# A change to a kernel

A Trainium2 kernel in raw Bass. Each change is traced through the code before it is run; then its result is given, and at the end why.

## The inputs

From the reference program:

~~~python
kernel_name = 'mk_conv_preact_d4_conv_nchw256_r2_aa28fd'
~~~

The reference program's inputs, by name, type and shape:

~~~text
x: float32 [2, 128, 48, 48]
L0_conv_W_cat: float32 [45, 128, 3, 3]
L0_conv_W_scale: float32 [128, 768, 1, 1]
L0_conv_gamma: float32 [128]
L0_conv_beta: float32 [128]
L1_conv_codebook: float32 [8192, 128]
L2_conv_Wk: float32 [1152, 128]
L2_conv_bk: float32 [1152]
L3_conv_off1_w: float32 [18, 128, 3, 3]
L3_conv_off1_b: float32 [18]
L3_conv_dw1: float32 [128, 128, 3, 3]
L3_conv_gn1_s: float32 [128]
L3_conv_gn1_b: float32 [128]
L3_conv_off2_w: float32 [18, 128, 3, 3]
L3_conv_off2_b: float32 [18]
L3_conv_dw2: float32 [128, 128, 3, 3]
L3_conv_gn2_s: float32 [128]
L3_conv_gn2_b: float32 [128]
~~~

## The kernel

This version passes the check below. Parts that the changes do not touch are left out, as marked.

~~~python
from contextlib import ExitStack
import numpy as np
import concourse.bass as bass
from concourse import mybir
P = 128
B, H, W = 2, 48, 48
HW = H * W
N = B * HW
WP = W + 2
HP = H + 2
PADDED = HP * WP
EPS = 1e-5
ROWS = 8
CH = ROWS * W
NCH = H // ROWS
TPC = CH // P
TILES = N // P
DIL = (1, 6, 12, 24, 36)
# ... lines 19 to 26 stand in the diff
PX = 512
NPX = N // PX
ALU = mybir.AluOpType
ACT = mybir.ActivationFunctionType
AX = mybir.AxisListType.X
F32 = mybir.dt.float32
BF16 = mybir.dt.bfloat16
U32 = mybir.dt.uint32
ROUND = float(2 ** 23)
def bc(ap, n):
    return ap.unsqueeze(len(ap.shape)).to_broadcast([*ap.shape, n])
def overlapped(v, half, rows):
    part, row, col = v.ap
    ap = [list(part), [row[0] * (rows - half), 2], [row[0], half], list(col)]
    return bass.AP(tensor=v.tensor, offset=v.offset, ap=ap)
class Tools:
    def __init__(self, nc):
        self.nc, self.n = nc, 0
    def sb(self, ctx, name, shape, dt=F32):
        self.n += 1
        return ctx.enter_context(self.nc.sbuf_tensor(f"{name}_{self.n}", shape, dt))
    def ps(self, ctx, name, shape, dt=F32):
        self.n += 1
        return ctx.enter_context(self.nc.psum_tensor(f"{name}_{self.n}", shape, dt))
    def sem(self, ctx, name):
        self.n += 1
        return ctx.enter_context(self.nc.semaphore(f"{name}_{self.n}"))
# ... lines 54 to 56 left out
    def wait_ge(self, sem, value):
        self.eng.wait_ge(sem, value)
        self.eng.sem_inc(self.spare, 1)
class Chain:
    def __init__(self, eng, sem):
        self.eng, self.sem, self.n = eng, sem, 0
# ... lines 63 to 75 left out
class ImageNorm:
    PS = 2
    def __init__(self, tools, ctx):
        self.stats = tools.sb(ctx, "n_stats", [P, NCH, 6])
# ... lines 80 to 92 left out
    def chained(self, dve, ins):
        self.steps += 1
        ins.then_inc(self.step, 1)
        dve.wait_ge(self.step, self.steps)
    def dve_moments(self, dve, src, wait=lambda q: None):
        for q in range(NCH):
            wait(q)
            last = dve.bn_stats(self.stats[:, q, :], src[:, q * CH:(q + 1) * CH])
        self.chained(dve, last)
        mean, square = self.mv[:, 0:1], self.mv[:, 1:2]
        self.chained(dve, dve.bn_aggr(self.mv[:], self.stats.rearrange("p q s -> p (q s)")))
        self.chained(dve, dve.scalar_tensor_tensor(square, mean, mean, square, ALU.mult, ALU.add))
        dve.sem_inc(self.moments_ready, 1)
    def pe(self, pe, use, gmat, ps):
        pe.wait_ge(self.moments_ready, use + 1)
        pe.matmul(ps, gmat, self.mv[:], start=True, stop=True).then_inc(self.group_ready, 1)
# ... lines 109 to 112 left out
    def dve_group(self, dve, use, ps):
# ... lines 114 to 116 left out
        self.chained(dve, dve.tensor_copy(gg[:], ps))
        self.chained(dve, dve.tensor_tensor(var, mean, mean, ALU.mult))
        self.chained(dve, dve.scalar_tensor_tensor(var, gg[:, 1:2], EPS, var, ALU.add, ALU.subtract))
        dve.sem_inc(self.var_ready, 1)
    def dve_scale(self, dve, use, gn=None):
# ... lines 122 to 124 left out
        self.chained(dve, dve.reciprocal(scale, tmp))
        self.chained(dve, dve.scalar_tensor_tensor(tmp, scale, var, scale, ALU.mult, ALU.mult))
        self.chained(dve, dve.tensor_scalar(tmp, tmp, -0.5, 1.5, ALU.mult, ALU.add))
        if gn is None:
            self.chained(dve, dve.tensor_tensor(scale, scale, tmp, ALU.mult))
            self.chained(dve, dve.scalar_tensor_tensor(shift, mean, -1.0, scale, ALU.mult, ALU.mult))
        else:
            self.chained(dve, dve.scalar_tensor_tensor(scale, scale, gn[:, 0:1], tmp, ALU.mult, ALU.mult))
            self.chained(dve, dve.tensor_tensor(shift, mean, scale, ALU.mult))
            self.chained(dve, dve.tensor_tensor(shift, gn[:, 1:2], shift, ALU.subtract))
        dve.sem_inc(self.affine, 1)
    def dve_affine(self, dve, use, ps, gn=None):
        self.dve_group(dve, use, ps)
        self.dve_scale(dve, use, gn)
class Depthwise:
    PS = ImageNorm.PS + TAPS
    def __init__(self, tools, ctx, a, x, xpad, gm32):
        self.a, self.x, self.xpad, self.gm32 = a, x, xpad, gm32
# ... lines 143 to 151 left out
        self.done = [tools.sem(ctx, "tap_done") for _ in range(B)]
# ... lines 153 to 155 left out
    def pe_norm(self, pe, b, ps):
        self.norm.pe(pe, b, self.gm32, ps[:, 0:2])
    def pe_kernels(self, pe, b, ps):
        pe.wait_ge(self.loaded, 32)
        pe.wait_ge(self.pooled_ready, b + 1)
        for k in range(TAPS):
            mm = pe.matmul(ps[:, 2 + k:3 + k], self.wk[:, k, :], self.pooled[:], start=True, stop=True)
        mm.then_inc(self.kern_ready, 1)
    def act_norm(self, act, b):
        self.norm.act(act, b)
        to = self.xpad[:, b * PADDED:(b + 1) * PADDED].rearrange("p (r w) -> p r w", w=WP)[:, 1:H + 1, 1:W + 1]
        act.activation(to, self.x[:, b, :].rearrange("p (r w) -> p r w", w=W), ACT.Identity,
                       bias=self.norm.shift[:], scale=self.norm.scale[:]).then_inc(self.applied, 1)
    def dve_norm(self, dve, b, ps):
        self.norm.dve_group(dve, b, ps[:, 0:2])
        self.dve_pool(dve, b)
    def dve_pool(self, dve, b):
        norm = self.norm
        norm.dve_scale(dve, b)
        norm.chained(dve, dve.scalar_tensor_tensor(self.pooled[:], norm.mv[:, 0:1], norm.scale[:], norm.shift[:],
                                                   ALU.mult, ALU.add))
        dve.sem_inc(self.pooled_ready, 1)
    def dve_kernels(self, dve, b, ps):
        dve.wait_ge(self.kern_ready, b + 1)
        self.norm.chained(dve, dve.tensor_tensor(self.kern[:], ps[:, 2:2 + TAPS], self.bk[:], ALU.add))
        self.norm.chained(dve, dve.tensor_scalar(self.kern[:], self.kern[:], 0.0, None, ALU.max))
        dve.wait_ge(self.applied, b + 1)
    def tap(self, dve, b, k):
        v = self.xpad[:, b * PADDED:(b + 1) * PADDED].rearrange("p (r w) -> p r w", w=WP)
        v = v[:, k // 3:k // 3 + H, k % 3:k % 3 + W]
        xb = self.x[:, b, :].rearrange("p (r w) -> p r w", w=W)
# ... lines 187 to 189 left out
def begin(nc, tools, x, xpad, gm32, loads):
    with ExitStack() as ctx:
        norm = ImageNorm(tools, ctx)
        ps = tools.ps(ctx, "n_ps", [P, ImageNorm.PS])
        x_in = [tools.sem(ctx, "x_in") for _ in range(B)]
# ... lines 195 to 200 left out
        def _(sp):
            sp.dma_start(x[:, 0, :], loads[0][1][:, 0, :]).then_inc(x_in[0], 16)
            sp.dma_start(gm32, loads[1][1]).then_inc(gm_in, 16)
            sp.dma_start(x[:, 1, :], loads[0][1][:, 1, :]).then_inc(x_in[1], 16)
            for to, array in loads[2:]:
                sp.dma_start(to, array).then_inc(loaded, 16)
            sp.wait_ge(loaded, 16 * len(loads[2:]))
        @block.gpsimd
        def _(pool):
            pool.memset(xpad[:], 0.0).then_inc(zeroed, 1)
        @block.vector
        def _(dve):
            for b in range(B):
# ... lines 214 to 217 left out
                norm.dve_affine(dve, b, ps[:])
        @block.tensor
        def _(pe):
            pe.wait_ge(gm_in, 16)
            for b in range(B):
                norm.pe(pe, b, gm32, ps[:])
        @block.scalar
        def _(act):
            for b in range(B):
                norm.act(act, b)
                act.wait_ge(zeroed, 1)
# ... lines 229 to 247 stand in the diff
        turned = tools.sem(ctx, "turned")
        step = tools.sem(ctx, "soft_step")
        shifted = tools.sem(ctx, "shifted")
        exped = tools.sem(ctx, "exped")
        split_done = tools.sem(ctx, "split_done")
        back = tools.sem(ctx, "turned_back")
        saved = tools.sem(ctx, "weights_saved")
        STEPS = 7
        block = ctx.enter_context(nc.Block())
        @block.gpsimd
        def _(pool):
            beside.pool(pool)
        @block.sync
        def _(sp):
            beside.sp(sp)
        @block.tensor
        def _(pe):
            def conv(r, s):
                pe.wait_ge(g_saved, r + 1)
                for t in range(TAPS):
                    for b in range(B):
                        at = b * PADDED + r * (ROWS * WP) + (t // 3) * WP + t % 3
                        win = xpad[:, bass.ds(at, ROWS * WP)].rearrange("p (r w) -> p r w", w=WP)[:, :, 0:W]
                        mm = pe.matmul(gps[s][b * NGP:(b + 1) * NGP, :], w_guide[:, t, :], win,
                                       start=t == 0, stop=t == TAPS - 1)
                mm.then_inc(conv_done, 1)
            def turn(r, s):
                pe.wait_ge(g_saved, SLOTS + r + 1)
                pe.wait_ge(shifted, r + 1)
                for t in range(TPC):
                    mm = pe.transpose(gtp[s][:, t * P:(t + 1) * P], gsb[:, s, t * P:(t + 1) * P], ident)
                mm.then_inc(turned, 1)
            def turn_back(r, s):
                pe.wait_ge(split_done, 1 + r + 1)
# ... lines 282 to 291 stand in the diff
                conv(r, r)
            pe.wait_ge(cast, 1)
            for r in range(NCH):
                turn(r, r % SLOTS)
                if r:
                    turn_back(r - 1, (r - 1) % SLOTS)
                if r + SLOTS < NCH:
                    conv(r + SLOTS, r % SLOTS)
            turn_back(NCH - 1, (NCH - 1) % SLOTS)
        @block.scalar
        def _(act):
            def save(r, s):
                act.wait_ge(conv_done, r + 1)
                act.wait_ge(turned, r + 1)
                act.copy(gsb[:, s, :], gps[s]).then_inc(g_saved, 1)
            def exp(r, s):
                act.wait_ge(shifted, SLOTS + r + 1)
# ... lines 309 to 318 stand in the diff
                save(r, r)
            for r in range(NCH):
                exp(r, r % SLOTS)
                if r:
# ... lines 323 to 335 stand in the diff
            for r in range(NCH):
                s = r % SLOTS
                def chained(n, ins):
                    ins.then_inc(step, 1)
                    dve.wait_ge(step, STEPS * r + n)
                dve.wait_ge(turned, SLOTS + r + 1)
                dve.wait_ge(shifted, SLOTS + r)
                g = gtp[s].rearrange("p (m c) -> p m c", m=M)[:, :, 0:NG].rearrange("p m (n k) -> p m n k", k=TAPS)
                chained(1, dve.tensor_reduce(mx[:], g, AX, ALU.max))
                dve.tensor_tensor(e[:, s].rearrange("p (m n) k -> p m n k", m=M), g,
                                  bc(mx.rearrange("p (m n) -> p m n", m=M), TAPS), ALU.subtract).then_inc(shifted, 1)
                dve.wait_ge(exped, r + 1)
                chained(2, dve.tensor_reduce(den[:], e[:, s], AX, ALU.add))
                chained(3, dve.reciprocal(den[:], den[:]))
                dve.wait_ge(split_done, 1 + r)
# ... lines 351 to 361 stand in the diff
    ops = []
    for q in range(H // (2 * ROWS)):
        for i, d in enumerate(DIL):
            taps = []
            for k in range(TAPS):
                dy, dx = (k // 3 - 1) * d, (k % 3 - 1) * d
                r0, r1 = max(2 * ROWS * q, -dy), min(2 * ROWS * (q + 1), H - dy)
                c0, c1 = max(0, -dx), min(W, W - dx)
                if r1 <= r0 or c1 <= c0:
                    continue
                n = r1 - r0
                halves = 1 if n * (c1 - c0) <= 512 else 2
                half = -(-n // halves)
                taps.append(dict(q=q, i=i, k=k, dy=dy, dx=dx, r0=r0, n=n, half=half, halves=halves,
                                 c0=c0, c1=c1, way="pe"))
            if i < POOLED:
                taps.sort(key=lambda o: o["k"] != TAPS // 2)
                whole = [o for o in taps[1:] if o["half"] * o["halves"] == o["n"]]
# ... lines 380 to 384 left out
            ops += taps
    return ops
def pieces(o):
    out = []
    for h in range(o["halves"]):
        start = o["r0"] + (o["n"] - o["half"]) * h
        at = start if h == 0 else o["r0"] + o["half"]
        while at < start + o["half"]:
            to = min(start + o["half"], (at // ROWS + 1) * ROWS)
            out.append((h, at - start, to - at, at, at // ROWS % 2))
            at = to
# ... lines 396 to 402 stand in the diff
    ways = {way: [n for n, o in enumerate(ops) if o["way"] == way] for way in ("acc", "pool", "pe")}
    of_way = {n: m for ns in ways.values() for m, n in enumerate(ns)}
    n_acc, n_pool, n_pe = (len(ways[way]) for way in ("acc", "pool", "pe"))
    STATS_AT = 12
    ends = [max(n for n, o in enumerate(ops) if o["q"] == q) for q in range(CHUNKS)]
    adds = [[n] if o["way"] == "pe" else [] for n, o in enumerate(ops)]
    for n in ways["acc"]:
        q, i = ops[n]["q"], ops[n]["i"]
        at = max(m for m, o in enumerate(ops) if o["q"] == q and o["i"] == i + 1)
        adds[at if i + 1 < POOLED else ends[q]].append(n)
    with ExitStack() as ctx:
        spread = [tools.ps(ctx, "spread", [P, 2, 512]) for _ in range(SPREADS)]
        yps = tools.ps(ctx, "y_ps", [P, 2, 512])
        buf = {way: [tools.sb(ctx, f"prod_{way}", [P, 2 * ROWS * W]) for _ in range(slots)]
# ... lines 417 to 423 left out
        y_free = tools.sem(ctx, "y_free")
        pe_spare = tools.sem(ctx, "pe_spare")
        block = ctx.enter_context(nc.Block())
        def product(n):
            slots = buf[ops[n]["way"]]
            return slots[of_way[n] % len(slots)]
        @block.tensor
        def _(pe):
# ... lines 432 to 453 stand in the diff
                def add_op(n, last):
                    o, m = ops[n], of_way[n]
                    cols = o["c1"] - o["c0"]
                    if o["way"] == "acc":
                        m_last = max(of_way[j] for j in ways["pool"] if (ops[j]["q"], ops[j]["i"]) == (o["q"], o["i"]))
                        pe.wait_ge(pooled, POOLS + b * n_pool + m_last + 1)
                    else:
                        pe.wait_ge(prod_ready, SPREADS + b * M + n + 1)
                    for h, hr, rows, row, bank in pieces(o):
                        src = product(n)[:, (h * o["half"] + hr) * cols:(h * o["half"] + hr + rows) * cols]
                        dst = yps[:, bank, 0:CH].rearrange("p (r w) -> p r w", w=W)[
                            :, row % ROWS:row % ROWS + rows, o["c0"]:o["c1"]]
                        mm = pe.matmul(dst, w_scale[:, o["i"] + 1, :], src.rearrange("p (r w) -> p r w", r=rows),
                                       start=False, stop=last, skip_group_check=True)
                    mm.then_inc(acc_free if o["way"] == "acc" else direct_free, 1)
# ... lines 469 to 471 left out
                for n in range(M):
                    if n + LAG < M:
                        spread_op(n + LAG)
                    q = ops[n]["q"]
# ... lines 476 to 484 left out
        def _(dve):
            dve.sem_inc(prod_ready, SPREADS)
            free = {"acc": (acc_free, ACCS, n_acc), "pool": (pooled, POOLS, n_pool), "pe": (direct_free, DIRECTS, n_pe)}
            with dve.Fori(0, B) as b:
                for n, o in enumerate(ops):
                    sem, slots, count = free[o["way"]]
                    dve.wait_ge(sem, slots + b * count + last_use(of_way[n], count, slots) + 1)
                    dve.wait_ge(spread_ready, b * M + n + 1)
                    half, halves, cols = o["half"], o["halves"], o["c1"] - o["c0"]
                    v = xpad[:, bass.ds(b * PADDED + (o["r0"] + o["dy"] + 1) * WP, o["n"] * WP)]
                    v = v.rearrange("p (r w) -> p r w", w=WP)[:, :, o["c0"] + o["dx"] + 1:o["c1"] + o["dx"] + 1]
                    to = product(n)[:, 0:halves * half * cols]
                    w = spread[n % SPREADS]
                    if halves == 1:
                        to = to.rearrange("p (r w) -> p r w", r=half)
                        w = w[:, 0, 0:half * cols].rearrange("p (r w) -> p r w", r=half)
                    else:
                        to = to.rearrange("p (h r w) -> p h r w", h=2, r=half)
                        w = w[:, :, 0:half * cols].rearrange("p h (r w) -> p h r w", r=half)
                        v = overlapped(v, half, o["n"])
                    dve.tensor_tensor(to, w, v, ALU.mult).then_inc(prod_ready, 1)
                    if o["q"] and n == ends[o["q"] - 1] + STATS_AT:
                        dve.wait_ge(y_free, 1 + b * CHUNKS + o["q"])
                        for j in range(2):
                            at = b * NCH + 2 * (o["q"] - 1) + j
                            dve.bn_stats(stats.rearrange("p q s -> p (q s)")[:, bass.ds(at * 6, 6)],
                                         y[:, bass.ds(at * CH, CH)])
        @block.sync
        def _(sp):
            beside.sp(sp)
        @block.gpsimd
        def _(pool):
            pool.sem_inc(pooled, POOLS)
            with pool.Fori(0, B) as b:
                acc = None
                for n, o in enumerate(ops):
                    if o["way"] == "acc":
                        acc = product(n).rearrange("p (r w) -> p r w", w=W)
                    if o["way"] != "pool":
                        continue
                    pool.wait_ge(prod_ready, SPREADS + b * M + n + 1)
                    pool.wait_ge(pooled, POOLS + b * n_pool + of_way[n])
                    row, cols = o["r0"] - 2 * ROWS * o["q"], o["c1"] - o["c0"]
                    to = acc[:, row:row + o["n"], o["c0"]:o["c1"]]
                    v = product(n)[:, 0:o["n"] * cols].rearrange("p (r w) -> p r w", w=cols)
                    pool.tensor_tensor(to, to, v, ALU.add).then_inc(pooled, 1)
        @block.scalar
        def _(act):
            act.sem_inc(y_free, 1)
            beside.act(act)
            with act.Fori(0, B) as b:
                for q in range(CHUNKS):
# ... lines 537 to 565 stand in the diff
        mv = tools.sb(ctx, "bn_mv", [P, 2])
        tmp = tools.sb(ctx, "bn_tmp", [P, 1])
        s = tools.sb(ctx, "bn_scale", [P, 1])
        t = tools.sb(ctx, "bn_shift", [P, 1])
        step = tools.sem(ctx, "bn_step")
        var_ready = tools.sem(ctx, "bn_var_ready")
        rooted = tools.sem(ctx, "bn_rooted")
        affine = tools.sem(ctx, "bn_affine")
        y_normed = tools.sem(ctx, "y_normed")
# ... lines 575 to 578 left out
        def _(dve):
            chain = Chain(dve, step)
            for b in range(B):
                for q in range(NCH - 2, NCH):
                    last = dve.bn_stats(stats[:, b * NCH + q, :], y[:, b * HW + q * CH:b * HW + (q + 1) * CH])
            chain(last)
            chain(dve.bn_aggr(mv[:], stats.rearrange("p q s -> p (q s)")))
            inv_sqrt(dve, chain, mv[:, 1:2], tmp[:], s[:], var_ready, rooted)
            chain(dve.tensor_tensor(s[:], s[:], gb[:, 0:1], ALU.mult))
            chain(dve.tensor_tensor(t[:], mv[:, 0:1], s[:], ALU.mult))
            chain(dve.tensor_tensor(t[:], gb[:, 1:2], t[:], ALU.subtract))
            dve.sem_inc(affine, 1)
            for b in range(B):
# ... lines 592 to 597 left out
                norm.dve_affine(dve, b, ps[:])
            dve.wait_ge(z_ready, 2)
            dve.tensor_tensor(zl[:, 0:HW], z[:, 0:HW], zh[:, 0:HW], ALU.subtract)
        @block.tensor
        def _(pe):
            for b in range(B):
                norm.pe(pe, b, gm32, ps[:])
        @block.scalar
        def _(act):
# ... lines 607 to 618 left out
class CodeSplit:
    SLOTS = 2
    def __init__(self, nc, tools, ctx, a, ch, cl):
        self.a, self.ch, self.cl = a, ch, cl
        self.ct = tools.sb(ctx, "codes_t", [P, self.SLOTS, PER * P])
        self.ct_in = [tools.sem(ctx, "codes_t_in") for _ in range(self.SLOTS)]
        self.high = tools.sem(ctx, "high_ready")
        self.low = tools.sem(ctx, "low_ready")
    def sp(self, sp):
        for g in range(GROUPS):
            s = g % self.SLOTS
            if g >= self.SLOTS:
                sp.wait_ge(self.low, g - self.SLOTS + 1)
            sp.dma_start(self.ct[:, s, :], self.a["codes_t"][:, g, :]).then_inc(self.ct_in[s], 16)
    def pool(self, pool):
        for g in range(GROUPS):
            s = g % self.SLOTS
            pool.wait_ge(self.ct_in[s], 16 * (g // self.SLOTS + 1))
            pool.tensor_copy(self.ch[g], self.ct[:, s, :]).then_inc(self.high, 1)
            pool.wait_ge(self.high, g + 1)
            pool.tensor_tensor(self.cl[g], self.ct[:, s, :], self.ch[g], ALU.subtract).then_inc(self.low, 1)
class CodeNorms:
    SLOTS = 2
    def __init__(self, nc, tools, ctx, a, nc2, half_norms):
        self.a, self.nc2, self.half_norms = a, nc2, half_norms
# ... lines 644 to 646 left out
        self.cn_in = [tools.sem(ctx, "codes_n_in") for _ in range(self.SLOTS)]
# ... lines 648 to 650 left out
    def sp(self, sp):
        for g in range(GROUPS):
# ... lines 653 to 655 left out
            sp.dma_start(self.cn[:, s, :], self.a["codes"][g * P:(g + 1) * P, :]).then_inc(self.cn_in[s], 16)
        sp.wait_ge(self.halved, 2)
        sp.dma_start(self.half_norms.rearrange("(g p) j -> p g j", p=P),
                     self.c2.rearrange("p (g j) -> p g j", g=GROUPS)).then_inc(self.stored, 16)
        sp.wait_ge(self.stored, 16)
    def act(self, act):
# ... lines 662 to 670 left out
        act.mul(self.nc2, self.c2[:], -0.5).then_inc(self.halved, 1)
        act.wait_ge(self.halved, 1)
        act.mul(self.c2[:], self.c2[:], 0.5).then_inc(self.halved, 1)
TABLE_PAD = W + 1
CORNERS = 4
JOBS = 2 * B
ITILES = TILES // B
OFF_COLS, OFF_PARTS = 32, 4
EARLY = -(-HW // PX)
def carve(region, sizes):
    at, out = 0, []
# ... lines 682 to 685 left out
def code_views(region):
    high, low = [], []
    for g in range(GROUPS):
        pair, n = region[:, g // 2 * 2 * PER * P:(g // 2 + 1) * 2 * PER * P], PER * P // 2
        high.append(pair[:, g % 2 * n:(g % 2 + 1) * n].bitcast(BF16))
        low.append(pair[:, (2 + g % 2) * n:(3 + g % 2) * n].bitcast(BF16))
    return high, low
def finale(nc, tools, a, half_norms, x, xpad, ident, gm32, gm8, nc2, depthwise, norm, places, out):
    PXT, STEPS = PX // P, GROUPS // 2
# ... lines 695 to 703 left out
    M = ITILES * TAPS
    LEAD_STORES = 2
# ... lines 706 to 708 left out
    ch, cl = code_views(region_code)
# ... lines 710 to 715 left out
    with ExitStack() as ctx:
# ... lines 717 to 721 left out
        z_late, zt, zq, delta, c0, c1 = carve(region_late, [PX * (NPX - EARLY), PX, PX, PX, PER * P, PER * P])
# ... lines 723 to 726 left out
        half = tools.sb(ctx, "half", [P, PXT, PER])
# ... lines 728 to 731 left out
        pos, low, entry, side, wt0, wt1, ix0, ix1, base, wo0, wo1, off_sum, bo0, bo1, gn0, gn1, osb, xt = carve(
# ... lines 733 to 743 left out
        SLOTS = len(quads)
# ... lines 745 to 772 left out
        cand_in = [tools.sem(ctx, "cand_in") for _ in range(2)]
# ... lines 774 to 793 left out
        quads_in = [tools.sem(ctx, "quads_in") for _ in range(SLOTS)]
# ... lines 795 to 809 left out
        tap_in = [tools.sem(ctx, "tap_in") for _ in range(2)]
# ... lines 811 to 876 left out
        def _(pe):
            def turn(S, h):
                pe.wait_ge(dve_took, BY_DVE * (S + 1) - 1 + h)
                pe.wait_ge(kept, 2 * S + h)
                for u in range(PXT):
                    mm = pe.transpose(turn_ps[:, u, :], run[S % 2][h][:, u * P:(u + 1) * P], ident)
                mm.then_inc(turned, 1)
            def turn_z(n):
                pe.wait_ge(delta_ready, n)
                z = chunk_of(z_early, z_late, n - 1)
                for u in range(PXT):
                    mm = pe.transpose(z_ps[:, u, :], z[:, u * P:(u + 1) * P], ident)
                mm.then_inc(zt_turned, 1)
            def turn_zq(n):
                pe.wait_ge(zq_in, 16 * PXT * n)
                for u in range(PXT):
                    mm = pe.transpose(z_ps[:, u, :], zq[:, u, :], ident)
                mm.then_inc(zq_turned, 1)
            def turn_x(c):
                pe.wait_ge(chunk_ready, NCH)
                pe.wait_ge(x_saved, 1 + c)
                for t in range(TPC):
                    at = (TPC * c + t) * P
                    mm = pe.transpose(xtp[:, t, :], y0[:, at:at + P], ident)
                mm.then_inc(x_turned, 1)
            def offset_conv(j, r, to):
                for t in range(TAPS):
                    g = t % OFF_PARTS
                    mm = pe.matmul(to[g * OFF_COLS:(g + 1) * OFF_COLS, :], w_off[j // B][:, t, :], window(j % B, r, t),
                                   start=t < OFF_PARTS, stop=t + OFF_PARTS >= TAPS)
                mm.then_inc(conv_done, 1)
            def lead_conv():
                pe.wait_ge(loaded, 16 * len(loads))
                pe.wait_ge(relued, 2)
                pe.wait_ge(x_saved, 1 + NCH)
                pe.wait_ge(off_saved, 1)
                offset_conv(0, 0, off_lead)
            def prepare(j, r, part):
                C = chunk_no(j, r)
                if part == "x":
# ... lines 917 to 919 left out
                    for t in range(TPC):
                        mm = pe.transpose(xtp[:, t, :], xc[:, t * P:(t + 1) * P], ident)
                    mm.then_inc(x_turned, 1)
# ... lines 923 to 925 left out
                else:
                    pe.wait_ge(off_saved, C + 2)
                    pe.wait_ge(pos_ready, C + 1)
                    for t in range(TPC):
                        mm = pe.matmul(otp[:, t, 0:2 * TAPS], osb[:, t * P:(t + 1) * P], off_sum,
                                       start=True, stop=True)
                    mm.then_inc(off_turned, 1)
# ... lines 933 to 947 left out
            def step(n, s):
                S = n * STEPS + s
                if S == STEPS:
                    pe.wait_ge(z1_ready, 6)
                for k in range(NPR):
# ... lines 953 to 961 left out
                    high, low_ = chunk_of(zh_early, zh_late, n), chunk_of(zl_early, zl_late, n)
                    pe.matmul(o, ch[g][:, w], high, start=True, stop=False)
                    pe.matmul(o, ch[g][:, w], low_, start=False, stop=False)
                    pe.matmul(o, cl[g][:, w], high, start=False, stop=True).then_inc(score_ready, 1)
# ... lines 966 to 974 left out
            def tile(j, r, u):
                T = tile_no(j, r, u)
                pe.wait_ge(weighted, T + 1)
                for g in range(3):
                    pe.wait_ge(turn_saved, 3 * T + g + 1)
                    for k in range(3):
                        for c in range(CORNERS):
                            mm = pe.matmul(tps[g][:, k * P:(k + 1) * P],
                                           quads[T % SLOTS][:, 3 * g + k, c * P:(c + 1) * P], ident,
                                           start=c == 0, stop=c == CORNERS - 1, is_transpose=True)
                    mm.then_inc(turn_done, 1)
                pe.wait_ge(y_saved, T + 1)
                pe.wait_ge(tap_in[j // B], 16)
                for g in range(3):
                    pe.wait_ge(turn_saved, 3 + 3 * T + g + 1)
                    for k in range(3):
                        mm = pe.matmul(yps, w_tap[j // B][:, 3 * g + k, :], turned_x[g][:, k * P:(k + 1) * P],
                                       start=g + k == 0, stop=g + k == 4)
                    mm.then_inc(mixed, 1)
# ... lines 994 to 1033 left out
        def _(act):
# ... lines 1035 to 1058 left out
            def save_offsets(j, r, ps):
# ... lines 1060 to 1062 left out
                act.activation(osb, ps, ACT.Identity, bias=b_off[j // B]).then_inc(off_saved, 1)
            def save_x(c):
                act.wait_ge(x_turned, c + 2)
                act.copy(xt[:, c * CH:(c + 1) * CH], lead_ps[:, 0:CH]).then_inc(x_saved, 1)
            def lead(n, s, late):
# ... lines 1068 to 1075 left out
                if at == (1, 0, False):
                    norm_.act(act, 0)
                    act.activation(y0[:], x[:, 0, :], ACT.Identity, bias=norm_.shift[:], scale=norm_.scale[:])\
                        .then_inc(chunk_ready, NCH)
# ... lines 1080 to 1090 left out
            def step(n, s):
                S = n * STEPS + s
# ... lines 1093 to 1119 left out
            def prepare(j, r, part):
                C = chunk_no(j, r)
                if part == "x":
# ... lines 1123 to 1126 left out
                    act.copy(xc.rearrange("p (r w) -> p r w", w=W), v).then_inc(chunk_ready, 1)
                    act.wait_ge(x_turned, C + 2)
                    act.wait_ge(stored, stored_by(j - 1))
                    act.copy(xt[:, r * CH:(r + 1) * CH], xtp.rearrange("p t c -> p (t c)")).then_inc(x_saved, 1)
                elif part == "conv":
                    save_offsets(j, r, off_ps)
            def tile(j, r, u):
                T = tile_no(j, r, u)
                for g in range(3):
                    act.wait_ge(turn_done, 3 * TPC + 3 * T + g + 1)
                    act.wait_ge(mixed, 3 * T + g + 1)
                    act.copy(turned_x[g], tps[g]).then_inc(turn_saved, 1)
                act.wait_ge(mixed, 3 + 3 * T + 3)
                act.copy(y[j % B][:, (TPC * r + u) * P:(TPC * r + u + 1) * P], yps).then_inc(y_saved, 1)
# ... lines 1141 to 1180 left out
        def _(dve):
# ... lines 1182 to 1190 left out
            def subtract(n, u):
                dve.wait_ge(summed, PER * (PXT * (n - 1) + u + 1))
                dve.tensor_tensor(fine[:, u, :], fine[:, u, :], half[:, u, :], ALU.subtract).then_inc(sel_step, 1)
# ... lines 1194 to 1210 left out
            def subtract_z(n):
                dve.wait_ge(zq_turned, 1 + n)
                dve.wait_ge(x_added, 1 + 2 * (n - 1))
                dve.tensor_tensor(delta, z_ps.rearrange("p u c -> p (u c)"), chunk_of(z_early, z_late, n - 1),
                                  ALU.subtract).then_inc(delta_ready, 1)
# ... lines 1216 to 1223 left out
            def place(j, r, rows):
                dve.wait_ge(pos_ready, 1 + chunk_no(j, r + rows))
# ... lines 1226 to 1232 left out
                dve.tensor_scalar(index[j % B][:, m], entry[:, m], float(TABLE_PAD), None, ALU.add)\
                    .then_inc(index_ready, rows)
# ... lines 1235 to 1304 left out
            parts = {(0, 12): (find, 0), (0, 14): (place_block, 0), (1, 2): (find, 1), (1, 4): (place_block, 1),
# ... lines 1306 to 1309 left out
            def step(n, s):
                S = n * STEPS + s
# ... lines 1312 to 1343 left out
            def tile(j, r, u):
                T = tile_no(j, r, u)
                n = TAPS * CORNERS
                if u == 0:
                    if T:
                        dve.wait_ge(weighted, T)
                    dve.tensor_copy(wps, weights[j % B][:, r * (TPC * n):(r + 1) * (TPC * n)]).then_inc(wps_ready, 1)
                q4 = quads[T % SLOTS].rearrange("p k (j c) -> p (k j) c", c=P)
                dve.wait_ge(quads_in[T % SLOTS], 16 * TAPS * (T // SLOTS + 1))
                dve.wait_ge(wps_ready, chunk_no(j, r) + 1)
                dve.tensor_tensor(q4, bc(wps[:, u * n:(u + 1) * n], P), q4, ALU.mult).then_inc(weighted, 1)
# ... lines 1355 to 1401 left out
        def _(pool):
            apart = Apart(pool, pool_spare)
            def gather(n, u):
# ... lines 1405 to 1411 left out
                pool.indirect_dma_start(cand[u % 2], None, a["codes"], off).then_inc(cand_in[u % 2], 16)
                pool.indirect_dma_start(half[:, u, :], None, half_norms, off).then_inc(cand_in[u % 2], 16)
# ... lines 1414 to 1420 left out
            def fetch(n, u):
# ... lines 1422 to 1425 left out
                pool.indirect_dma_start(zq[:, u, :], None, a["codes"].rearrange("r (j c) -> (r j) c", c=P),
                                        bass.IndirectOffsetOnAxis(code[:, u:u + 1], 0)).then_inc(zq_in, 16)
            def add(n):
                at = slice((n - 1) * PX, n * PX)
# ... lines 1430 to 1433 left out
            def step(n, s):
                if not n:
                    return
                if n == NPX - 1 and s == 0:
                    apart.wait_ge(stored, stored_by(0))
                    apart.wait_ge(ends_stored, 16 * 2 * JOBS)
                    rows(0)
# ... lines 1441 to 1452 left out
                if s == STEPS - 1:
                    fetch(n, 2)
                    fetch(n, 3)
                    if n == NPX - 1:
                        apart.wait_ge(score_ready, UNITS - NPR)
                        rows(1)
                    add(n)
            def rows(T):
# ... lines 1461 to 1465 left out
                for k in range(TAPS):
                    at = t * TAPS + k
                    pool.indirect_dma_start(quads[T % SLOTS][:, k, :], None, table[j].rearrange("n s c -> n (s c)"),
                                            bass.IndirectOffsetOnAxis(index[j % B][:, at:at + 1], 0))\
                        .then_inc(quads_in[T % SLOTS], 16)
            def first_job():
# ... lines 1472 to 1474 left out
                rows(2)
                gather(NPX, 2)
                gather(NPX, 3)
                rows(3)
                for u in range(PXT):
                    fetch(NPX, u)
                rows(5)
                apart.wait_ge(x_added, 1 + 2 * NPX)
                rows(4)
                for T in range(6, ITILES):
                    rows(T)
# ... lines 1486 to 1489 left out
            halves = ((slice(0, late), slice(HW, HW + late), z_early, zh_early, zl_early),
                      (slice(late, HW), slice(0, HW - late), z_late, zh_late, zl_late))
            for src, at, z, zh, zl in halves:
                pool.tensor_scalar(z[:, at], image[:, src], norm.scale[:], norm.shift[:], ALU.mult, ALU.add)\
                    .then_inc(z1_ready, 1)
            pool.wait_ge(z1_ready, 2)
            for src, at, z, zh, zl in halves:
                pool.tensor_copy(zh[:, at], z[:, at]).then_inc(z1_ready, 1)
            pool.wait_ge(z1_ready, 4)
            for src, at, z, zh, zl in halves:
                pool.tensor_tensor(zl[:, at], z[:, at], zh[:, at], ALU.subtract).then_inc(z1_ready, 1)
            search_steps(step)
            first_job()
            for j in range(1, JOBS):
                apart.wait_ge(stored, stored_by(j))
                for t in range(ITILES):
                    rows(ITILES * j + t)
        @block.sync
        def _(sp):
            depthwise.sp(sp)
            for to, array in loads:
                sp.dma_start(to, array).then_inc(loaded, 16)
# ... lines 1512 to 1517 left out
            def store(j, r, rows):
                flat = table[j].rearrange("n s c -> n (s c)")
                for s in range(CORNERS):
                    at = TABLE_PAD + r * CH - (s // 2 * W + s % 2)
                    to = flat[at:at + rows * CH, s * P:(s + 1) * P].rearrange("(t p) c -> p t c", p=P)
                    v = xt[:, r * CH:(r + rows) * CH]
                    sp.dma_start(to, v.rearrange("p (t c) -> p t c", c=P)).then_inc(stored, 16)
            for h in range(LEAD_STORES):
                rows = NCH // LEAD_STORES
                sp.wait_ge(x_saved, 1 + (h + 1) * rows)
                store(0, h * rows, rows)
# ... lines 1529 to 1532 left out
            for j in range(1, JOBS):
                for r in range(NCH):
# ... lines 1535 to 1542 left out
def program(nc, a, out):
    tools = Tools(nc)
    with ExitStack() as ctx:
        x = tools.sb(ctx, "x", [P, B, HW])
        xpad = tools.sb(ctx, "xpad", [P, B * PADDED + WP])
        ident = tools.sb(ctx, "ident", [P, P])[:]
        gm32 = tools.sb(ctx, "gm32", [P, P])[:]
        gm8 = tools.sb(ctx, "gm8", [P, P])[:]
        depthwise = Depthwise(tools, ctx, a, x, xpad, gm32)
        code_region = tools.sb(ctx, "code_region", [P, 10240])
        lead_region = tools.sb(ctx, "lead_region", [P, 7080])
        nc2 = tools.sb(ctx, "nc2", [P, GROUPS * PER])[:]
        gb = tools.sb(ctx, "gamma_beta", [P, 2])
        stats = tools.sb(ctx, "y_stats", [P, N // CH, 6])
# ... lines 1557 to 1563 stand in the diff
        norm = ImageNorm(tools, ctx)
        z, zh, zl = carve(early_region[:], [PX * EARLY, PX * EARLY // 2, PX * EARLY // 2])
        norm_between(nc, tools, x, y, stats, gb, gm32, norm, z, zh.bitcast(BF16), zl.bitcast(BF16))
        finale(nc, tools, a, half_norms, x, xpad, ident, gm32, gm8, nc2, depthwise, norm,
               (code_region[:], lead_region[:], early_region[:], max_region[:], late_region[:]), out)
def layouts(i):
    f = np.float32
    t = np.ascontiguousarray
    def taps(w):
        return t(w.reshape(w.shape[0], P, TAPS).transpose(1, 2, 0))
    n = np.arange(N).reshape(TILES, P).T % HW
    k = np.arange(TAPS)
    base = np.stack([(n // W)[:, :, None] - 1 + k // 3, (n % W)[:, :, None] - 1 + k % 3], -1)
    base = base.reshape(P, TILES, 2 * TAPS)
    return {
        "x": t(i["x"].reshape(B, P, HW).transpose(1, 0, 2)),
        "w_cat": t(np.pad(taps(i["L0_conv_W_cat"]), ((0, 0), (0, 0), (0, NGP - NG)))),
        "w_scale": t(i["L0_conv_W_scale"].reshape(P, NB + 1, P).transpose(2, 1, 0)),
        "gamma_beta": t(np.stack([i["L0_conv_gamma"], i["L0_conv_beta"]], 1)),
        "codes_t": t(i["L1_conv_codebook"].reshape(GROUPS, P, PER, P).transpose(3, 0, 2, 1))
        .reshape(P, GROUPS, PER * P),
        "codes": i["L1_conv_codebook"].reshape(CODES // PER, PER * P),
        "wk": t(i["L2_conv_Wk"].reshape(P, TAPS, P).transpose(2, 1, 0)),
        "bk": i["L2_conv_bk"].reshape(P, TAPS),
        **{f"w_off{s}": t(np.pad(taps(i[f"L3_conv_off{s}_w"]), ((0, 0), (0, 0), (0, OFF_COLS - 2 * TAPS))))
           for s in (1, 2)},
        **{f"b_off{s}": np.pad(i[f"L3_conv_off{s}_b"], (0, P - 2 * TAPS)).reshape(P, 1) for s in (1, 2)},
        "off_sum": np.tile(np.eye(OFF_COLS, 2 * TAPS, dtype=f), (OFF_PARTS, 1)),
        **{f"w_tap{s}": taps(i[f"L3_conv_dw{s}"]) for s in (1, 2)},
        **{f"gn{s}": t(np.stack([i[f"L3_conv_gn{s}_s"], i[f"L3_conv_gn{s}_b"]], 1)) for s in (1, 2)},
        "base": base.astype(f),
# ... lines 1595 to 1602 stand in the diff
    from concourse.bass_utils import run_bass_kernel_spmd
    arrays = layouts({k: np.asarray(v) for k, v in inputs.items()})
    nc = bacc.Bacc("TRN2", target_bir_lowering=False, num_devices=1)
    a = {k: nc.dram_tensor(f"in_{k}", v.shape, mybir.dt.from_np(v.dtype), kind="ExternalInput").ap()
         for k, v in arrays.items()}
    out = nc.dram_tensor("out", [P, B, HW], F32, kind="ExternalOutput").ap()
    program(nc, a, out)
    r = run_bass_kernel_spmd(nc, [{f"in_{k}": v for k, v in arrays.items()}], core_ids=[0])
    return r.results[0]["out"].transpose(1, 0, 2).reshape(B, P, H, W)
~~~

## The check

Each version is built for the chip and then run in the instruction-level simulator with its race detector on. The run must end, and the outputs must be finite and agree with the reference within bounds. A version can fail by a data race, a semaphore race, a deadlock, NaN or inf, wrong values, a read of memory that it has not written, or a refusal by the build. The simulator fills memory that was never written with NaN and refuses most reads of bytes that still belong to an earlier tile.

## Change 1, to the kernel above

~~~diff
--- before.py
+++ after.py
@@ -19,8 +19,8 @@
 NB = len(DIL)
 TAPS = 9
 NG = NB * TAPS
-NA = 4 * TAPS
 NGP = 64
+ROW = 32
 CODES = 8192
 GROUPS = 8
 PER = CODES // P // GROUPS
@@ -229,19 +229,19 @@
                 to = xpad[:, b * PADDED:(b + 1) * PADDED].rearrange("p (r w) -> p r w", w=WP)
                 act.activation(to[:, 1:H + 1, 1:W + 1], x[:, b, :].rearrange("p (r w) -> p r w", w=W),
                                ACT.Identity, bias=norm.shift[:], scale=norm.scale[:]).then_inc(applied, 1)
-def guidance(nc, tools, xpad, w_guide, ident, ident_b, a_sel, b_sel, wta, wtb, beside):
+def guidance(nc, tools, xpad, w_guide, ident, ident_b, sel, ids, wta, wtb, wta_turned, turned_in, beside):
     SLOTS, M = 2, B * TPC
     with ExitStack() as ctx:
         gps = [tools.ps(ctx, "g_ps", [P, 512])[:, 0:CH] for _ in range(SLOTS)]
         gtp = [tools.ps(ctx, "gt_ps", [P, 512])[:, 0:CH] for _ in range(SLOTS)]
-        wap = [tools.ps(ctx, "wa_ps", [P, 1024], BF16)[0:3 * NA, 0:B * CH] for _ in range(SLOTS)]
-        wbp = [tools.ps(ctx, "wb_ps", [P, 1024], BF16)[0:3 * TAPS, 0:B * CH] for _ in range(SLOTS)]
+        wap = [tools.ps(ctx, "wa_ps", [P, 1024], BF16)[:, 0:B * CH] for _ in range(SLOTS)]
+        wbp = [tools.ps(ctx, "wb_ps", [P, 1024], BF16)[0:ROW, 0:B * CH] for _ in range(SLOTS)]
         gsb = tools.sb(ctx, "g_sb", [P, SLOTS, CH])
         mx = tools.sb(ctx, "g_max", [P, M * NB])
         e = tools.sb(ctx, "g_exp", [P, SLOTS, M * NB, TAPS])
         den = tools.sb(ctx, "g_den", [P, M * NB])
         res = tools.sb(ctx, "g_res", [P, M, NG])
-        w3 = tools.sb(ctx, "w_split", [P, SLOTS, M, NG, 3], BF16)
+        w3 = tools.sb(ctx, "w_split", [P, SLOTS, M, NB, ROW], BF16)
         cast = tools.sem(ctx, "cast")
         conv_done = tools.sem(ctx, "conv_done")
         g_saved = tools.sem(ctx, "g_saved")
@@ -282,10 +282,10 @@
                 pe.wait_ge(saved, r + 1)
                 for b in range(B):
                     for t in range(TPC):
-                        w = w3[:, s, B * t + b].rearrange("p k n -> p (k n)")
+                        w = w3[:, s, B * t + b].rearrange("p i n -> p (i n)")
                         at = slice(b * CH + t * P, b * CH + (t + 1) * P)
-                        pe.transpose(wap[s][:, at], w[:, 0:3 * NA], ident_b)
-                        mm = pe.transpose(wbp[s][:, at], w[:, 3 * NA:3 * NG], ident_b)
+                        pe.transpose(wap[s][:, at], w[:, 0:P], ident_b)
+                        mm = pe.transpose(wbp[s][:, at], w[:, P:P + ROW], ident_b)
                 mm.then_inc(back, 1)
             pe.sem_inc(g_saved, SLOTS)
             for r in range(SLOTS):
@@ -309,10 +309,18 @@
                 act.activation(e[:, s], e[:, s], ACT.Exp).then_inc(exped, 1)
             def keep(r, s):
                 act.wait_ge(back, SLOTS + r + 1)
-                for to, ps in ((wta, wap[s]), (wtb, wbp[s])):
+                for to, ps in ((wta, wap[s]), (wtb[0:ROW, :], wbp[s])):
                     cp = act.copy(to.rearrange("p (b n) -> p b n", b=B)[:, :, r * CH:(r + 1) * CH],
                                   ps.rearrange("p (b n) -> p b n", b=B))
                 cp.then_inc(saved, 1)
+            def turn_rows(r):
+                act.wait_ge(saved, SLOTS + r + 1)
+                cols = slice(r * CH, (r + 1) * CH)
+                half = P // 2
+                for to, src in ((wta_turned[half:P, :], wta[0:half, :]), (wta_turned[0:half, :], wta[half:P, :]),
+                                (wtb[half:half + ROW, :], wtb[0:ROW, :])):
+                    act.dma_start(to.rearrange("p (b n) -> p b n", b=B)[:, :, cols],
+                                  src.rearrange("p (b n) -> p b n", b=B)[:, :, cols]).then_inc(turned_in[r // 2], 16)
             act.sem_inc(turned, SLOTS)
             act.sem_inc(saved, SLOTS)
             for r in range(SLOTS):
@@ -323,13 +331,15 @@
                     keep(r - 1, (r - 1) % SLOTS)
                 if r + SLOTS < NCH:
                     save(r + SLOTS, r % SLOTS)
+                if r:
+                    turn_rows(r - 1)
             keep(NCH - 1, (NCH - 1) % SLOTS)
-            act.wait_ge(saved, SLOTS + NCH)
+            turn_rows(NCH - 1)
         @block.vector
         def _(dve):
             dve.tensor_copy(ident_b, ident).then_inc(cast, 1)
-            for sel, identities in (a_sel, b_sel):
-                dve.tensor_copy(sel[:], bc(identities[:], P)).then_inc(cast, 1)
+            dve.tensor_copy(sel[:], bc(ids[:], P)).then_inc(cast, 1)
+            dve.memset(w3[:], 0.0).then_inc(cast, 1)
             dve.sem_inc(shifted, SLOTS)
             dve.sem_inc(back, SLOTS)
             dve.sem_inc(split_done, 1)
@@ -351,11 +361,15 @@
                 chained(4, dve.tensor_tensor(res.rearrange("p m (n k) -> p (m n) k", k=TAPS), e[:, s],
                                              bc(den[:], TAPS), ALU.mult))
                 dve.wait_ge(back, r + 1)
-                high, mid, low = (w3[:, s, :, :, n] for n in range(3))
-                chained(5, dve.tensor_copy(high, res[:]))
-                chained(6, dve.tensor_tensor(res[:], res[:], high, ALU.subtract))
-                chained(7, dve.tensor_copy(mid, res[:]))
-                dve.tensor_tensor(low, res[:], mid, ALU.subtract).then_inc(split_done, 1)
+                if r == 0:
+                    dve.wait_ge(cast, 3)
+                parts = w3[:, s, :, :, 0:3 * TAPS].rearrange("p m i (k n) -> p m i k n", n=3)
+                high, mid, low = (parts[:, :, :, :, n] for n in range(3))
+                res4 = res.rearrange("p m (i k) -> p m i k", k=TAPS)
+                chained(5, dve.tensor_copy(high, res4))
+                chained(6, dve.tensor_tensor(res4, res4, high, ALU.subtract))
+                chained(7, dve.tensor_copy(mid, res4))
+                dve.tensor_tensor(low, res4, mid, ALU.subtract).then_inc(split_done, 1)
 POOLED = 4
 DIRECT = (1, 3, 5)
 def branch_ops():
@@ -396,7 +410,7 @@
     return out
 def last_use(m, count, slots):
     return m - slots if m >= slots else max(j for j in range(count) if j % slots == m % slots) - count
-def branches(nc, tools, xpad, wta, wtb, sel_a, sel_b, w_scale, y, stats, beside):
+def branches(nc, tools, xpad, wta, wtb, wta_turned, turned_in, sel, w_scale, y, stats, beside):
     SPREADS, LAG, ACCS, POOLS, DIRECTS = 3, 3, POOLED, 5, 4
     ops = branch_ops()
     M, CHUNKS = len(ops), H // (2 * ROWS)
@@ -432,22 +446,30 @@
             apart = Apart(pe, pe_spare)
             pe.sem_inc(direct_free, DIRECTS)
             pe.sem_inc(acc_free, ACCS)
-            with pe.Fori(0, B) as b:
+            for b in range(B):
                 def spread_op(n):
                     o = ops[n]
                     half, c0, c1 = o["half"], o["c0"], o["c1"]
                     apart.wait_ge(prod_ready, SPREADS + b * M + last_use(n, M, SPREADS) + 1)
-                    wt, sel, kk = (wta, sel_a, o["i"] * TAPS + o["k"]) if o["i"] < 4 else (wtb, sel_b, o["k"])
+                    if b == 0 and (n == 0 or ops[n - 1]["q"] < o["q"]):
+                        pe.wait_ge(turned_in[o["q"]], 16 * 3 * 2)
                     for h in range(o["halves"]):
+                        other = (h + n) % 2
+                        if o["i"] < 4:
+                            wt, group = (wta, o["i"]) if not other else (wta_turned, (o["i"] + 2) % 4)
+                        else:
+                            wt, group = wtb, 2 * other
+                        rows = slice(group * ROW, group * ROW + 3 * TAPS)
                         at = b * HW + (o["r0"] + (o["n"] - half) * h) * W
-                        v = wt[:, bass.ds(at, half * W)].rearrange("p (r w) -> p r w", w=W)[:, :, c0:c1]
+                        v = wt[rows, at:at + half * W].rearrange("p (r w) -> p r w", w=W)[:, :, c0:c1]
                         to = spread[n % SPREADS][:, h, 0:half * (c1 - c0)].rearrange("p (r w) -> p r w", r=half)
-                        mm = pe.matmul(to, sel[:, kk, :], v, start=True, stop=True)
+                        mm = pe.matmul(to, sel[rows, o["k"], :], v, start=True, stop=True)
                     mm.then_inc(spread_ready, 1)
                 def start_chunk(q):
                     pe.wait_ge(y_free, b * CHUNKS + q + 1)
                     for j in range(2):
-                        v = xpad[:, bass.ds(b * PADDED + ((2 * q + j) * ROWS + 1) * WP, ROWS * WP)]
+                        at = b * PADDED + ((2 * q + j) * ROWS + 1) * WP
+                        v = xpad[:, at:at + ROWS * WP]
                         pe.matmul(yps[:, j, 0:CH].rearrange("p (r w) -> p r w", w=W), w_scale[:, 0, :],
                                   v.rearrange("p (r w) -> p r w", w=WP)[:, :, 1:W + 1], start=True, stop=False,
                                   skip_group_check=True)
@@ -537,29 +559,28 @@
                     act.wait_ge(y_ready, b * CHUNKS + q + 1)
                     to = y[:, bass.ds(b * HW + q * 2 * CH, 2 * CH)].rearrange("p (h n) -> p h n", h=2)
                     act.copy(to, yps[:, :, 0:CH]).then_inc(y_free, 1)
-def layer0(nc, tools, a, x, xpad, gm32, gm8, ident, codes, y, stats, gb):
+def layer0(nc, tools, a, x, xpad, gm32, gm8, ident, codes, y, wta_turned, stats, gb):
     with ExitStack() as ctx:
         w_guide = tools.sb(ctx, "w_guide", [P, TAPS, NGP])
         w_scale = tools.sb(ctx, "w_scale", [P, NB + 1, P])
         ident_b = tools.sb(ctx, "ident_b", [P, P], BF16)
         with ExitStack() as ctx:
-            sel_a = tools.sb(ctx, "sel_a", [3 * NA, NA, P], BF16)
-            sel_b = tools.sb(ctx, "sel_b", [3 * TAPS, TAPS, P], BF16)
-            id3a = tools.sb(ctx, "id3a", [3 * NA, NA])
-            id3b = tools.sb(ctx, "id3b", [3 * TAPS, TAPS])
-            wta = tools.sb(ctx, "wta", [3 * NA, N], BF16)
-            wtb = tools.sb(ctx, "wtb", [3 * TAPS, N], BF16)
+            sel = tools.sb(ctx, "sel", [P, TAPS, P], BF16)
+            ids = tools.sb(ctx, "ids", [P, TAPS])
+            wta = tools.sb(ctx, "wta", [P, N], BF16)
+            wtb = tools.sb(ctx, "wtb", [P, N], BF16)
+            turned_in = [tools.sem(ctx, "rows_turned") for _ in range(NCH // 2)]
             begin(nc, tools, x, xpad, gm32,
-                  [(x[:], a["x"]), (gm32, a["gm32"]), (ident, a["ident"]), (gm8, a["gm8"]), (id3a[:], a["id3a"]),
-                   (id3b[:], a["id3b"]), (w_guide[:], a["w_cat"]), (w_scale[:], a["w_scale"]),
+                  [(x[:], a["x"]), (gm32, a["gm32"]), (ident, a["ident"]), (gm8, a["gm8"]), (ids[:], a["ids"]),
+                   (w_guide[:], a["w_cat"]), (w_scale[:], a["w_scale"]),
                    (gb[:], a["gamma_beta"])])
             ch, cl, nc2, half_norms = codes
             with ExitStack() as parts:
-                guidance(nc, tools, xpad, w_guide, ident, ident_b[:], (sel_a, id3a), (sel_b, id3b), wta, wtb,
+                guidance(nc, tools, xpad, w_guide, ident, ident_b[:], sel, ids, wta, wtb, wta_turned, turned_in,
                          CodeSplit(nc, tools, parts, a, ch, cl))
             with ExitStack() as parts:
                 beside = CodeNorms(nc, tools, parts, a, nc2, half_norms)
-                branches(nc, tools, xpad, wta, wtb, sel_a, sel_b, w_scale, y, stats, beside)
+                branches(nc, tools, xpad, wta, wtb, wta_turned, turned_in, sel, w_scale, y, stats, beside)
 def norm_between(nc, tools, x, y, stats, gb, gm32, norm, z, zh, zl):
     with ExitStack() as ctx:
         ps = tools.ps(ctx, "n_ps", [P, ImageNorm.PS])
@@ -1557,7 +1578,8 @@
         half_norms = nc.dram_tensor("half_norms", [CODES // PER, PER], F32).ap()
         ch, cl = code_views(code_region[:])
         y = lead_region[:, 0:N]
-        layer0(nc, tools, a, x, xpad, gm32, gm8, ident, (ch, cl, nc2, half_norms), y, stats, gb)
+        wta_turned = lead_region[:, N:N + N // 2].bitcast(BF16)
+        layer0(nc, tools, a, x, xpad, gm32, gm8, ident, (ch, cl, nc2, half_norms), y, wta_turned, stats, gb)
         early_region = tools.sb(ctx, "early_region", [P, 5120])
         max_region = tools.sb(ctx, "max_region", [P, 10240])
         late_region = tools.sb(ctx, "late_region", [P, 5632])
@@ -1595,8 +1617,7 @@
         "ident": np.eye(P, dtype=f),
         "gm32": np.kron(np.eye(32), np.full((4, 4), 1 / 4)).astype(f),
         "gm8": np.kron(np.eye(8), np.full((16, 16), 1 / 16)).astype(f),
-        "id3a": np.repeat(np.eye(NA, dtype=f), 3, axis=0),
-        "id3b": np.repeat(np.eye(TAPS, dtype=f), 3, axis=0),
+        "ids": np.tile(np.pad(np.repeat(np.eye(TAPS, dtype=f), 3, axis=0), ((0, ROW - 3 * TAPS), (0, 0))), (4, 1)),
     }
 def kernel(**inputs):
     import concourse.bacc as bacc
~~~

### Trace

1. Hunks in order.
   - Constants: `NA` goes, `ROW = 32` comes.
   - `guidance` signature and buffers: `wap` grows to 128 partitions, `wbp` takes 32, `w3` becomes `[P, 2, 6, 5, 32]` bf16.
   - `turn_back`: transposes of columns 0:128 and 128:160.
   - `keep` writes `wtb[0:ROW]`; the new `turn_rows` issues three ACT DMAs per `r`, on `turned_in[r // 2]`.
   - ACT order: `turn_rows(r - 1)` after the saves; the last `act.wait_ge(saved, SLOTS + NCH)` is replaced by `turn_rows(NCH - 1)`.
   - DVE: one `sel` copy, a memset of `w3`, a wait on `cast`, a new split layout.
   - `branches`: a Python loop on PE, a wait on `turned_in`, K=27 matmuls from row groups.
   - `layer0`, `program`, `layouts`: the buffers `sel`, `ids`, `wta_turned` and the semaphore list.

2. Does the padded layout agree with the selector? `parts` splits `0:3 * TAPS` as `(k n)` with n=3, so tap k, part n sits at column 3k+n of block i. After the transpose, block i<4 occupies partitions 32i to 32i+26 of `wap`, and block 4 occupies 0 to 26 of `wbp`. `ids` is `np.repeat(np.eye(TAPS), 3, axis=0)`, 27x9, padded to 32 rows and tiled four times: row 32g+3k+n has its 1 in column k. `sel[rows, o["k"], :]` therefore sums high, mid and low of tap k onto all 128 outputs. The values agree for every group.

3. Are columns 27..31 of `w3` read before being written? PE transposes all 160 columns. `dve.memset(w3[:], 0.0).then_inc(cast, 1)` is the third increment of `cast`, after the `ident_b` copy (1) and `sel` (2). At r=0 DVE waits `cast` 3 before `chained(5, ...)`. PE's `turn_back(0)` waits `split_done` 2, raised by DVE's `low` write of r=0, later than that wait. The memset covers both slots, so r=1 needs no further wait. PE's own wait for `cast` 1 can be met only by the first copy, because the Trainium skill states VectorE's queue is strict FIFO.

4. Are the DVE shapes legal? `high` is p, m(6, stride 160), i(5, stride 32), k(9, stride 3); `res4` is p,6,5,9. That is three free dimensions, like the `p m n k` operands of the printed subtraction on `e`. Element counts match, 270 each. The chain 5, 6, 7 keeps seven counted steps per trip: `STEPS = 7` holds, with `low` going to `split_done`.

5. PSUM in `guidance`: 768 bf16 columns are 1536 bytes, inside one 2 KiB bank. `gps`, `gtp`, `wap`, `wbp` at two each give eight banks. The bf16 transposes have 128 contiguous output columns starting at multiples of 128, so each 4-byte pair is aligned, which is the form the Trainium skill calls right. Transposing 32 columns gives output partitions 0..31, matching `wbp[0:ROW]`.

6. `turn_rows` timing. `saved` starts at 2. `keep(0)` brings it to 3; `turn_rows(0)` waits `SLOTS + 0 + 1` = 3. Middle trip r=3 in the loop: `keep(2)` gives 5 and `turn_rows(2)` waits 5. Last: `keep(5)` gives 8, `turn_rows(5)` waits 8. The increment sits on the second copy, and ScalarE is FIFO, so both copies are covered. Could the wait hold up something PE needs? `save(r + SLOTS)` precedes it in program order, and what it waits for is ACT's own earlier copy; no cycle.

7. Do the DMAs overlap with later ACT writes? `turn_rows(0)` reads columns 0:384 of each image half; `keep(1)` writes 384:768. The `wtb` destination is partitions 64..95, while ACT writes 0..31. `wta_turned` lies at float columns 4608 to 6911 of `lead_region`, below 7080, and `y` ends at 4608. No bytes are shared.

8. Do all DMAs land before use? Each `turned_in[r // 2]` collects two trips of three DMAs, 2 * 3 * 16 = 96, and PE waits `16 * 3 * 2` = 96. Only the full sum is waited for, so the shared semaphore hazard for DMAs in flight does not bite. Chunk q covers output rows 16q to 16q+15, written by r=2q and 2q+1, and `at` uses `r0`, inside that chunk. Both images' columns travel with the same DMA, so the wait only at b=0 suffices for b=1. The wait fires at n=0 and at each change of q; `ops` is built in order of q, with q = 0, 1, 2 and three semaphores.

9. Are the DMAs still in flight at the end of `guidance` a danger to freed storage? They read `wta` and `wtb`, and their semaphores live in `layer0`, beyond both blocks. PE waits for all three before leaving `branches`, so no later tenant of those bytes starts before them. `wta`, `wtb` and `sel` themselves are written in the previous block.

10. Group arithmetic. `wta_turned[64:128]` holds `wta[0:64]`: block 0 to group 2, 1 to 3, 2 to 0, 3 to 1, which is `(i + 2) % 4`. Block 4 uses `wtb` at group 0 or 2, partitions 0 or 64; the DMA filled 64..95. `sel` and `v` take the same `rows`, so both operands start together at 0, 32, 64 or 96. The Trainium skill allows those four row starts. Rows 96..122 stay inside 128. The highest risk here is a builder check on start 96, and no printed line shows one.

11. Do different row tiles write one PSUM bank together? That pair is a collision by the Trainium skill. Within an op, h=0 and h=1 go to separate 2 KiB banks of `spread`. Ops n and n+1 use other slots. Op n+3 reuses the slot only after `prod_ready` reaches `SPREADS + b * M + n + 1`, DVE's product of n, which itself waited for n's `spread_ready`. `yps` is written with K=128 only. Three spreads of two banks plus `yps` make eight banks; nothing is shared.

12. Is one `spread_ready` increment on the last of two concurrent row tiles enough? The Trainium skill says matmuls complete in program order, so the last covers h=0.

13. Python loop in place of `Fori`. At b=0, n=0, `last_use` is negative and the wait falls to 1..3, met by the initial `SPREADS`. At b=1 it equals the old expression. `at` ints replace `bass.ds`; the largest `v` end in `spread_op` is 4608 for b=1. The closures are called in the same iteration. The remaining uses of `b` in left-out lines would receive an integer.

14. Loads: `ids` is in `loads[2:]` and SP waits for all of them. `id3a` and `id3b` vanish from loads and layouts together. SBUF: `sel_a` (9216 B) and the rest go, `sel` costs 2304 B and `w3` grows 600 B; a net fall.

15. Weighing: no access remains unordered and the counts meet. The riskiest new access is PE's read of `wta_turned`, filled by DMA in an earlier block; `pe.wait_ge(turned_in[o["q"]], 16 * 3 * 2)` closes it. A refusal of row start 96 is the remaining doubt. The forecast is a pass.

Verdict before the run: it passes the check (chance of passing: 82 in 100).

### Result

The version passed the check. It also gave the right result on a Trainium2 chip.

## Why change 1 passed

A near version failed with a semaphore race:

~~~text
SemaphoreRace: PE (I-687) waits for semaphore $112 rows_turned_41 >= 96, which can be met by Activation (I-476) (incremented it to 16), Activation (I-477) (incremented it to 32), Activation (I-478) (incremented it to 48), Activation (I-488) (incremented it to 64), Activation (I-489) (incremented it to 80), Activation (I-490) (incremented it to 96) and also by Activation (I-518) (incremented it to 208), Activation (I-519) (incremented it to 224), Activation (I-520) (incremented it to 240), Activation (I-525) (incremented it to 256), Activation (I-526) (incremented it to 272), Activation (I-527) (incremented it to 288): on hardware the wait may pass after either.
~~~

From that version to this one:

~~~diff
--- before.py
+++ after.py
@@ -321,5 +321,5 @@
                                 (wtb[half:half + ROW, :], wtb[0:ROW, :])):
                     act.dma_start(to.rearrange("p (b n) -> p b n", b=B)[:, :, cols],
-                                  src.rearrange("p (b n) -> p b n", b=B)[:, :, cols]).then_inc(turned_in, 16)
+                                  src.rearrange("p (b n) -> p b n", b=B)[:, :, cols]).then_inc(turned_in[r // 2], 16)
             act.sem_inc(turned, SLOTS)
             act.sem_inc(saved, SLOTS)
@@ -453,5 +453,5 @@
                     apart.wait_ge(prod_ready, SPREADS + b * M + last_use(n, M, SPREADS) + 1)
                     if b == 0 and (n == 0 or ops[n - 1]["q"] < o["q"]):
-                        pe.wait_ge(turned_in, 16 * 3 * 2 * (o["q"] + 1))
+                        pe.wait_ge(turned_in[o["q"]], 16 * 3 * 2)
                     for h in range(o["halves"]):
                         other = (h + n) % 2
@@ -570,5 +570,5 @@
             wta = tools.sb(ctx, "wta", [P, N], BF16)
             wtb = tools.sb(ctx, "wtb", [P, N], BF16)
-            turned_in = tools.sem(ctx, "rows_turned")
+            turned_in = [tools.sem(ctx, "rows_turned") for _ in range(NCH // 2)]
             begin(nc, tools, x, xpad, gm32,
                   [(x[:], a["x"]), (gm32, a["gm32"]), (ident, a["ident"]), (gm8, a["gm8"]), (ids[:], a["ids"]),
~~~

The easiest place to break is PE's read of `wta_turned` and of the second copy in `wtb`. ACT-issued DMAs fill both in the guidance block, and up to 18 may be in flight. Each `turn_rows(r)` issues three DMAs of 16, so the trips r = 2q and r = 2q+1 bring `turned_in[q]` to 2 * 3 * 16 = 96. PE waits for that at chunk q: `pe.wait_ge(turned_in[o["q"]], 16 * 3 * 2)`. Since 96 is everything that semaphore ever receives, the wait passes only when all six DMAs of its chunk have landed.

The near version gave all 18 DMAs one `turned_in` and waited for `16 * 3 * 2 * (o["q"] + 1)`. Its message shows PE I-687 waiting for 96. That value can be met by I-476 to I-478 and I-488 to I-490, or also by I-518 to I-520 and I-525 to I-527, which count on to 288. Likely these are chunk 0's six and the last chunk's six.

The rule is in the message and in the Trainium skill's DMA page: transfers in flight together finish independently, so increments of later ones can fill an earlier wait's count. The three differing places (the increment, the wait and the allocation) split the semaphore by chunk. A wrong result of the near version on a chip: not run.

The trace in hindsight. The forecast was right. Step 8 decided it: 96 per semaphore, all of it waited for, and three semaphores for three chunks. It names the hazard of DMAs in flight sharing a semaphore and closes it with the full sum. It does not work out that one semaphore with thresholds 96, 192 and 288 would fail. The result settles step 10's open doubt: operands starting at partition 96 were accepted by the build, and the chip gave the right result. Step 13 rested partly on left-out lines for the other uses of `b`, and step 10 on the absence of a printed check.

To carry over. When a consumer waits for groups of DMAs that may be in flight together, check that each wait asks for the full total its semaphore can receive before that wait has passed, with a separate semaphore per group, rather than rising thresholds on a shared one.
